# A change to a kernel

A Trainium2 kernel in Tile for eight cores. Each change is traced through the code before it is run; then its result is given, and at the end why.

## The inputs

From the reference program:

~~~python
kernel_name = 'mk_conv_preact_d2_conv_nchw128_r2_6216d5'
~~~

The reference program's inputs, by name, type and shape, before any split over the cores:

~~~text
x: bfloat16 [2, 64, 128, 128]
L0_conv_e0b0c1: bfloat16 [64, 64, 3, 3]
L0_conv_e0b0c2: bfloat16 [64, 64, 3, 3]
L0_conv_e0b1c1: bfloat16 [64, 64, 3, 3]
L0_conv_e0b1c2: bfloat16 [64, 64, 3, 3]
L0_conv_e1b0c1: bfloat16 [64, 64, 3, 3]
L0_conv_e1b0c2: bfloat16 [64, 64, 3, 3]
L0_conv_e1b0ds: bfloat16 [64, 64, 1, 1]
L0_conv_e1b1c1: bfloat16 [64, 64, 3, 3]
L0_conv_e1b1c2: bfloat16 [64, 64, 3, 3]
L0_conv_e2b0c1: bfloat16 [64, 64, 3, 3]
L0_conv_e2b0c2: bfloat16 [64, 64, 3, 3]
L0_conv_e2b0ds: bfloat16 [64, 64, 1, 1]
L0_conv_e2b1c1: bfloat16 [64, 64, 3, 3]
L0_conv_e2b1c2: bfloat16 [64, 64, 3, 3]
L0_conv_dec0w: bfloat16 [64, 64, 2, 2]
L0_conv_dec1w: bfloat16 [64, 64, 2, 2]
L1_conv_w_off: bfloat16 [18, 64, 3, 3]
L1_conv_b_off: bfloat16 [18]
L1_conv_w_def: bfloat16 [64, 64, 3, 3]
~~~

## The kernel

This version passes the check below. Parts that the changes do not touch are left out, as marked.

~~~python
from contextlib import ExitStack
import numpy as np
import concourse.bass as bass
import concourse.tile as tile
from concourse import dve_ops, mybir
from concourse.masks import make_identity
from concourse.replica_groups import get_cc_xor_peer_info
F32 = mybir.dt.float32
BF = mybir.dt.bfloat16
I32 = mybir.dt.int32
U32 = mybir.dt.uint32
AF = mybir.ActivationFunctionType
ALU = mybir.AluOpType
PS = bass.MemoryType.PSUM
BN = float(1.0 / np.sqrt(1.0 + 0.001))
BN2 = BN * BN
BIG = 3.0e38
# ... lines 18 to 23 stand in the diff
WPAIRS = [("e0b0c1", "e0b0c2"), ("e0b1c1", "e0b1c2"), ("e1b0c1", "e2b0c1"),
          ("e1b0c2", "e1b1c1"), ("e1b1c2", "e2b0c2"), ("e2b1c1", "e2b1c2")]
def input_shard_spec():
    return {"x": ("core_a", None, None, None)}
def kernel(tc, ins, outs):
    ET = mybir.EngineType
    with tc.manual_schedule(engines={ET.PE, ET.Activation, ET.DVE, ET.Pool, ET.SP}), ExitStack() as keep:
        _body(tc, ins, outs, keep)
def _body(tc, ins, outs, keep):
    nc = tc.nc
    x, out = ins["x"], outs[0]
    W = lambda n: ins["L0_conv_" + n]
    V, A, P, T = nc.vector, nc.scalar, nc.gpsimd, nc.tensor
    kp = keep.enter_context(tc.sbuf_pool(name="keep", bufs=1))
    conv_pools = ExitStack()
    cp = conv_pools.enter_context(tc.sbuf_pool(name="const", bufs=1))
    ap = conv_pools.enter_context(tc.sbuf_pool(name="act", bufs=1))
    tp = conv_pools.enter_context(tc.sbuf_pool(name="tmp", bufs=2))
    conv_ps = ExitStack()
    pT = conv_ps.enter_context(tc.tile_pool(name="psT", bufs=3, space=PS))
    pC = conv_ps.enter_context(tc.tile_pool(name="psC", bufs=4, space=PS))
    pM = conv_ps.enter_context(tc.tile_pool(name="psM", bufs=1, space=PS))
    xr = ap.tile([128, 20, 128], BF, name="xr")
    x2f = ap.tile([128, 16, 128], BF, name="x2f")
    wn = {}
    def load_pair(a, b, eng):
        t = cp.tile([128, 576], BF, name="wn_" + a)
        eng.dma_start(out=t[0:64, :], in_=W(a).rearrange("o i a b -> o (i a b)"))
        eng.dma_start(out=t[64:128, :], in_=W(b).rearrange("o i a b -> o (i a b)"))
        wn[a] = t
    load_pair(*WPAIRS[0], A)
    load_pair(*WPAIRS[1], nc.sync)
    b_sp = nc.sync.partition_id() % 4
    pid_v = V.partition_id()
    pid_a = A.partition_id()
    def rows_of(start, n):
        return x[0, :, bass.ds(start, n), :].rearrange("c (i p) w -> p c i w", p=2)
    own = nc.sync.snap(b_sp * 32, min_val=0, max_val=96)
    top = nc.sync.snap((b_sp * 32 + 124) % 128, min_val=0, max_val=124)
    bot = nc.sync.snap((b_sp * 32 + 32) % 128, min_val=0, max_val=124)
    for p in range(2):
        nc.sync.dma_start(out=xr[p * 64:(p + 1) * 64, 2:18, :], in_=rows_of(own, 32)[p])
    load_pair(*WPAIRS[2], A)
    load_pair(*WPAIRS[3], nc.sync)
    for p in range(2):
        nc.sync.dma_start(out=xr[p * 64:(p + 1) * 64, 0:2, :], in_=rows_of(top, 4)[p])
        nc.sync.dma_start(out=xr[p * 64:(p + 1) * 64, 18:20, :], in_=rows_of(bot, 4)[p])
    for a, b in WPAIRS[4:]:
        load_pair(a, b, nc.sync)
    wds = cp.tile([128, 64], BF, name="wds")
    nc.sync.dma_start(out=wds[0:64, :], in_=W("e1b0ds").rearrange("o i a b -> o (i a b)"))
    nc.sync.dma_start(out=wds[64:128, :], in_=W("e2b0ds").rearrange("o i a b -> o (i a b)"))
    wdec = cp.tile([128, 2, 256], BF, name="wdec")
    for n in range(2):
        for h in range(2):
            nc.sync.dma_start(out=wdec[h * 64:(h + 1) * 64, n, :], in_=W("dec%dw" % n).rearrange("c o k l -> c (o k l)"))
    wdefn = cp.tile([64, 576], BF, name="wdefn")
    nc.sync.dma_start(out=wdefn[:], in_=ins["L1_conv_w_def"].rearrange("o i a b -> o (i a b)"))
    woffn = cp.tile([32, 576], BF, name="woffn")
    nc.sync.dma_start(out=woffn[0:18, :], in_=ins["L1_conv_w_off"].rearrange("o i a b -> o (i a b)"))
    Lb = kp.tile([128, 64], BF, name="Lb")
    bo = ins["L1_conv_b_off"].rearrange("(k t) -> t k", t=2)
    ident = kp.tile([128, 128], BF, name="ident")
# ... lines 87 to 108 left out
    A.activation(warm[:], epst[:], AF.Sqrt)
# ... lines 110 to 112 left out
    P.affine_select(out=smat[:], in_=smat[:], pattern=[[0, 2], [1, 32], [0, 2]],
                    compare_op=ALU.is_equal, fill=0.0, base=0, channel_multiplier=-1)
# ... lines 115 to 124 left out
    V.tensor_add(out=tmpm[:, 0:1], in0=oh[:, 0:1], in1=oh[:, 4:5])
    V.tensor_add(out=tmpm[:, 1:2], in0=oh[:, 3:4], in1=oh[:, 7:8])
    V.memset(mk[:], 1.0)
    for c0, src in ((0, 0), (2, 1)):
        V.tensor_scalar(out=mk[:, c0:c0 + 1], in0=tmpm[:, src:src + 1], scalar1=-1.0, scalar2=1.0, op0=ALU.mult, op1=ALU.add)
    V.tensor_copy(out=mk[0:64, 1:2], in_=mk[0:64, 0:1])
    V.tensor_copy(out=mk[64:128, 3:4], in_=mk[64:128, 2:3])
    mkc = {}
    for nm, v in (("bn", BN), ("bn2", BN2), ("bn5", BN * BN2 * BN2), ("big", BIG)):
        t = cp.tile([128, 4], F32, name="mk_" + nm)
        V.tensor_scalar(out=t[:], in0=mk[:], scalar1=v, scalar2=None, op0=ALU.mult)
        mkc[nm] = t
    lowm = kp.tile([128, 1], F32, name="lowm")
    V.reduce_sum(out=lowm[:], in_=ident[:].rearrange("p (h j) -> p h j", h=2)[:, :, 18:36], axis=mybir.AxisListType.XY)
    V.tensor_scalar(out=lowm[:], in0=lowm[:], scalar1=-1.0, scalar2=None, op0=ALU.mult)
# ... lines 140 to 142 left out
    V.reduce_sum(out=p16[:], in_=ident[:].rearrange("p (g j) -> p g j", j=16), axis=mybir.AxisListType.X)
    V.reduce_sum(out=m16[:], in_=ident[:].rearrange("p (g j) -> p j g", j=16), axis=mybir.AxisListType.X)
    V.reduce_sum(out=m8[:], in_=ident[:].rearrange("p (a i) -> p i a", i=8), axis=mybir.AxisListType.X)
    lv1 = L1[:].rearrange("p n a k (r o) -> p n a k r o", r=2)
    lv2 = L2[:].rearrange("p n a k (r o) -> p n a k r o", r=2)
    def ev(e, o, i):
        if e is A:
            A.activation(o, i, AF.Copy)
# ... lines 151 to 161 left out
    def prep_parts(pair):
        a = pair[0]
        t = wn[a]
        if a in S1:
            i0 = S1.index(a)
            js = slice(i0, i0 + 2)
# ... lines 168 to 191 left out
    def prep_def(e):
# ... lines 193 to 197 left out
        for h in range(2):
            hp = slice(h * 64, h * 64 + 64)
            for o, i in ((Wp[hp], pdf[hp, h:8:2, :]), (W8[hp, h, :], pdf[hp, 8, :])):
                if e is A:
                    A.activation(o, i, AF.Copy, scale=-1.0)
                else:
                    V.tensor_scalar(out=o, in0=i, scalar1=-1.0, scalar2=None, op0=ALU.mult)
    def prep_off(typ):
        def f(e):
            p = transposed(woffn, 18, typ)
            for rows, a, rout in {0: [(slice(0, 128), 0, 0)], 1: [(slice(0, 128), 1, 1)],
                                  2: [(slice(0, 64), 1, 0), (slice(64, 128), 0, 1)]}[typ]:
# ... lines 210 to 220 left out
    A.activation(mav[:], pm[:], AF.Copy, scale=1.0 / 16)
    A.activation(mav2[:], pm[:], AF.Copy, scale=1.0 / 32768)
    pp = prep_parts(WPAIRS[0])
    pp[0](A), pp[1](V), pp[2](A)
    for f in prep_parts(WPAIRS[1]):
        f(A)
    def to_e2(mv, name):
        V.scalar_tensor_tensor(out=mv[:, 1:2], in0=mv[:, 0:1], scalar=mv[:, 0:1], in1=mv[:, 1:2], op0=ALU.mult, op1=ALU.add)
    img = T.snap((T.partition_id() // 4) * 4, min_val=0, max_val=4)
    def group_stats(slots, n, avg, name):
# ... lines 231 to 233 left out
        V.reduce_sum(out=g[:, 0:2], in_=pm_[:, 0:8 * n].rearrange("p (a b n) -> p b a n", b=2, n=n), axis=mybir.AxisListType.XY)
        V.scalar_tensor_tensor(out=g[:, 2:3], in0=g[:, 0:1], scalar=g[:, 0:1], in1=g[:, 1:2], op0=ALU.mult, op1=ALU.subtract)
        V.tensor_scalar(out=g[:, 2:3], in0=g[:, 2:3], scalar1=0.0, scalar2=None, op0=ALU.min)
        A.activation(g[:, 3:4], g[:, 2:3], AF.Sqrt, bias=epst[:], scale=-1.0)
        V.reciprocal(out=g[:, 1:2], in_=g[:, 3:4])
# ... lines 239 to 241 left out
        V.bn_stats(out=st[:, q, :], in_=xr[:, 2 + 4 * q:6 + 4 * q, :].rearrange("p a b -> p (a b)"))
    mv1 = cp.tile([128, 2], F32, name="mv1")
    V.bn_aggr(out=mv1[:], in_=st[:].rearrange("p a b -> p (a b)"))
# ... lines 245 to 253 left out
    for f in prep_parts(WPAIRS[2]):
        f(A)
    pp3 = prep_parts(WPAIRS[3])
    pp3[0](A)
# ... lines 258 to 260 left out
    V.tensor_scalar(out=rm[:], in0=mk[:, 0:4:2], scalar1=rstd1, scalar2=None, op0=ALU.mult)
    for lo, hi, sc in ((0, 2, rm[:, 0:1]), (2, 6, rstd1), (6, 12, rstd1), (12, 18, rstd1), (18, 20, rm[:, 1:2])):
        V.tensor_scalar(out=X0[:, lo:hi, 1:129], in0=xr[:, lo:hi, :], scalar1=mu1, scalar2=sc, op0=ALU.subtract, op1=ALU.mult)
    pp3[1](A)
    pp3[2](A)
    keep_warm(4)
    code = kp.tile([128, 384], F32, name="code")
# ... lines 268 to 271 left out
    zrow = kp.tile([128, 64], BF, name="zrow")
    s16 = kp.tile([8, 2, 8, 8], F32, name="s16")
    ones = kp.tile([128, 128], F32, name="ones")
    def far_constants():
        ci = cp.tile([128, 384], I32, name="codei")
        P.iota(ci[:], pattern=[[1, 384]], base=1, channel_multiplier=384)
        P.tensor_copy(out=code[:], in_=ci[:])
        xi2 = cp.tile([128, 128], I32, name="xi2")
        P.iota(xi2[:], pattern=[[1, 128]], base=0, channel_multiplier=0)
        P.tensor_copy(out=iox[:], in_=xi2[:])
        P.tensor_tensor(out=pair2[:], in0=ident[:, 0:64], in1=ident[:, 64:128], op=ALU.add)
        P.memset(zrow[:], 0.0)
        P.memset(dyf[:], 0.0)
        P.memset(ones[:], 1.0)
        P.tensor_copy(out=s16[:], in_=ident[0:8, 0:8].unsqueeze(1).unsqueeze(3).to_broadcast([8, 2, 8, 8]))
        def pstt(out, in0, scalar, in1, op0, op1):
            t = cp.tile([128, in0.free_size()], F32, name="pt%d" % len(pts))
            pts.append(t)
# ... lines 290 to 293 left out
        P.tensor_scalar(out=col(0), in0=negq[:], scalar1=-1.0, scalar2=None, op0=ALU.mult)
        P.tensor_scalar(out=col(1), in0=col(0), scalar1=64.0, scalar2=None, op0=ALU.is_ge)
        pstt(out=col(2), in0=col(1), scalar=-64.0, in1=col(0), op0=ALU.mult, op1=ALU.add)
        P.tensor_scalar(out=col(2), in0=col(2), scalar1=36.0, scalar2=None, op0=ALU.subtract)
        P.tensor_scalar(out=col(3), in0=col(2), scalar1=9.0, scalar2=None, op0=ALU.is_ge)
        pstt(out=col(4), in0=col(3), scalar=-9.0, in1=col(2), op0=ALU.mult, op1=ALU.add)
        P.tensor_scalar(out=col(5), in0=col(4), scalar1=3.0, scalar2=None, op0=ALU.is_ge)
        pstt(out=col(5), in0=col(4), scalar=6.0, in1=col(5), op0=ALU.is_ge, op1=ALU.add)
        P.tensor_scalar(out=col(7), in0=col(1), scalar1=-2.0, scalar2=1.0, op0=ALU.mult, op1=ALU.add)
        P.tensor_scalar(out=col(8), in0=col(1), scalar1=39.0, scalar2=2.0, op0=ALU.mult, op1=ALU.subtract)
# ... lines 304 to 310 left out
        P.tensor_copy(out=ipf[:], in_=ip[:])
        off = cp.tile([128, 1], F32, name="roff")
        pstt(out=off[:], in0=col(1), scalar=16.0, in1=col(3), op0=ALU.mult, op1=ALU.add)
        P.tensor_add(out=off[:], in0=off[:], in1=col(5))
        P.tensor_scalar(out=dcon[:, :, 0], in0=ipf[:], scalar1=off[:], scalar2=None, op0=ALU.add)
        P.tensor_scalar(out=dcon[:, :, 1:10], in0=iox[:, 0:9].unsqueeze(1).to_broadcast([128, 9, 9]), scalar1=col(4), scalar2=None, op0=ALU.is_equal)
# ... lines 317 to 324 left out
        P.tensor_sub(out=dif[:], in0=tab[:, 1], in1=tab[:, 0])
        pstt(out=tab[:, 1], in0=dif[:], scalar=col(3), in1=tab[:, 0], op0=ALU.mult, op1=ALU.add)
        chv = dcon[:, :, 10:18].rearrange("p a (c h) -> p a c h", h=2)
        cv = tab[:, 1, 0:36].rearrange("p (a b) -> p a b", b=4)
        P.tensor_scalar(out=chv[:, :, :, 1], in0=cv, scalar1=col(1), scalar2=None, op0=ALU.mult)
        P.tensor_sub(out=chv[:, :, :, 0], in0=cv, in1=chv[:, :, :, 1])
        P.tensor_copy(out=dcon[:, :, 18:22], in_=tab[:, 1, 36:72].rearrange("p (a b) -> p a b", b=4))
        P.tensor_copy(out=dcb[:], in_=dcon[:])
        for h in range(2):
            nc.sync.dma_start(out=rtab[h, 0:162, 384:408].rearrange("(r a) x -> r a x", a=9), in_=dcb[64 * h + 36:64 * h + 54])
        nc.sync.dma_start(out=dtab[0], in_=zrow[0:39, :])
        nc.sync.dma_start(out=dtab[129:131].rearrange("a b c -> (a b) c"), in_=zrow[0:78, :])
    zero(L1[:, 6:8])
    for t in (Lds, L1[:, 8:10], W8, Ldec, Loff, Lb):
        zero(t[:])
    def halo_bufs(buf, w, name):
        own_n = buf.shape[1] - 7
        src = ap.tile([128, 10, 4, w], BF, name=name + "s")
        dst = ap.tile([128, 10, 4, w], BF, name=name + "d")
        zero(src[:])
        for e in (0, 9):
            zero(dst[:, e])
        return buf, w, own_n, src, dst
    halo0 = halo_bufs(F0, 128, "hx0")
    oas = [kp.tile([128, 8, 512], BF, name="oa%d" % i) for i in range(4)]
    fla = kp.tile([128, 8, 1], F32, name="fla")
    for n in range(2):
        for rin in range(2):
            h = slice(rin * 64, rin * 64 + 64)
            for l in range(2):
                P.tensor_copy(out=Ldec[h, n, rin, l, :].rearrange("p (k o) -> p k o", k=2),
                              in_=wdec[h, n, :].rearrange("p (o k l) -> p l k o", k=2, l=2)[:, l])
    E1 = [act_tile(n, 64, "E1_%d" % n) for n in (11, 10, 9, 15)]
    halo1 = halo_bufs(E1[3], 64, "hx1")
    E2 = [act_tile(n, 32, "E2_%d" % n) for n in (7, 6, 5, 4)]
    X2n = act_tile(20, 128, "X2n", kp)
    D0 = ap.tile([128, 8, 64], BF, name="D0")
    rt = kp.tile([128, 9, 128], BF, name="rt")
    rtab = nc.dram_tensor("rtab", [2, 192, 408], BF)
    dtab = nc.dram_tensor("dtab", [131, 39, 64], BF)
    xg = nc.dram_tensor("xg", [128, 8, 2048], BF)
    xp = nc.dram_tensor("xp", [128, PAD + 128 + PAD, 64], BF)
    wd = nc.dram_tensor("wd", [4, 9, 2, 2, 256], BF)
    XT = kp.tile([128, 40, 64], BF, name="XT")
    DT = kp.tile([128, 40, 64], BF, name="DT")
    D2T = kp.tile([128, 40, 64], BF, name="D2T")
    hs = ap.tile([128, 10, 256], BF, name="hs")
    hd = ap.tile([128, 10, 256], BF, name="hd")
    zero(hs[:])
    for e in (0, 9):
        zero(hd[:, e])
    for set_ in range(3):
        for r in range(2):
            nc.sync.dma_start(out=Lb[0:1, set_ * 18 + r * 9:set_ * 18 + r * 9 + 9], in_=bo[1 if set_ < 2 else 0].unsqueeze(0))
    P.memset(Lb[32:33, 0:36], 1.0)
    kxi = cp.tile([65, 12, 3], I32, name="kxi")
    P.iota(kxi[64:65], pattern=[[0, 12], [1, 3]], base=-1, channel_multiplier=0)
    P.tensor_copy(out=Lb[64:65, 0:36], in_=kxi[64:65].rearrange("p a b -> p (a b)"))
    xo = kp.tile([128, 3, 128], BF, name="xo")
    zero(xo[:])
    P.memset(xo[0:1], 1.0)
    P.memset(xo[64:65], 1.0)
    xi = cp.tile([33, 3, 128], I32, name="xi")
    P.iota(xi[32:33], pattern=[[0, 3], [1, 128]], base=0, channel_multiplier=0)
    P.tensor_copy(out=xo[32:33], in_=xi[32:33])
    negqi = cp.tile([128, 1], I32, name="negqi")
    P.iota(negqi[:], pattern=[[0, 1]], base=0, channel_multiplier=-1)
    negq = kp.tile([128, 1], F32, name="negq")
    P.tensor_copy(out=negq[:], in_=negqi[:])
    sv = cp.tile([128, 2, 18], F32, name="sv")
    for h in range(2):
        P.tensor_tensor(out=sv[:, h], in0=ident[:, h * 64:h * 64 + 18], in1=ident[:, h * 64 + 18:h * 64 + 36], op=ALU.add)
    sel = kp.tile([128, 2, 18, 64], BF, name="sel")
    P.tensor_copy(out=sel[:], in_=sv[:].unsqueeze(3).to_broadcast([128, 2, 18, 64]))
# ... lines 399 to 406 stand in the diff
        for i, n in groups:
            ps = pC.tile([128, 512], F32, name="pc")
            pv = ps[:, 0:n * w].rearrange("p (a b) -> p a b", a=n)
            lst = mms(i, n)
            for j, (l, r) in enumerate(lst):
                T.matmul(pv, l, r, start=(j == 0), stop=(j == len(lst) - 1))
            ev_fn(i, n, pv)
            for _ in range(fe):
                fill.pop(0)(V)
    def split(n, g):
        return [(i, min(g, n - i)) for i in range(0, n, g)]
    def mm_s1(ci, src, w):
        return lambda i, n: [(L1[:, ci, a, kx, :], src[:, i + a:i + a + n, kx:kx + w]) for a in range(2) for kx in range(3)]
    def ev_relu(dst, w, scale, masks, off=0):
        key = {BN: "bn", BN2: "bn2", BN * BN2 * BN2: "bn5"}[scale]
        def f(i0, n, pv):
            j = 0
            while j < n:
                if i0 + j in masks:
                    m = masks[i0 + j]
                    A.activation(dst[:, off + i0 + j, 1:w + 1], pv[:, j, :], AF.Relu, scale=mkc[key][:, m:m + 1])
                    j += 1
                    continue
                k = j
                while k < n and i0 + k not in masks:
                    k += 1
                A.activation(dst[:, off + i0 + j:off + i0 + k, 1:w + 1], pv[:, j:k, :], AF.Relu, scale=scale)
                j = k
        return f
    def ev_res(dst, w, res, roff, masks, off=0):
        def f(i0, n, pv):
            j = 0
            while j < n:
                k = j + 1
                s0 = BIG
                if i0 + j in masks:
                    m = masks[i0 + j]
                    s0 = mkc["big"][:, m:m + 1]
                else:
                    while k < n and i0 + k not in masks:
                        k += 1
                V.custom_op(dve_ops.TENSOR_ADD_SAT, out=dst[:, off + i0 + j:off + i0 + k, 1:w + 1], in0=pv[:, j:k, :],
                                    in1=res[:, i0 + j + roff:i0 + k + roff, 1:w + 1], s0=s0, s1=0.0)
                j = k
        return f
    def halo_send(h):
        buf, w, own_n, src, dst = h
        V.tensor_copy(out=src[:, bass.ds(pid_v + 2, 1), :, :], in_=buf[:, own_n:own_n + 4, 1:w + 1].unsqueeze(1))
        V.tensor_copy(out=src[:, bass.ds(pid_v, 1), 0:3, :], in_=buf[:, 4:7, 1:w + 1].unsqueeze(1))
        sf = src[:].rearrange("p a b c -> p a (b c)")
        df = dst[:].rearrange("p a b c -> p a (b c)")
        with tc.collective(replica_groups=GROUPS, shared_outs=[df[:, 1:9]], sems=1) as cc:
            (recv,) = cc.sems
            inc = cc.remote_dma_broadcast_einops(df[:, 1:9], sf[:, 1:9], remote_sem=recv, rearrange="R p S f -> S p R f")
            cc.wait_inc(recv, inc, acquire=[df[:, 1:9]])
    def halo_recv(h):
        buf, w, own_n, src, dst = h
        V.tensor_scalar(out=buf[:, 0:4, 1:w + 1].unsqueeze(1), in0=dst[:, bass.ds(pid_v, 1), :, :], scalar1=mk[:, 0:1], scalar2=None, op0=ALU.mult)
        A.activation(buf[:, own_n + 4:own_n + 7, 1:w + 1].unsqueeze(1), dst[:, bass.ds(pid_a + 2, 1), 0:3, :], AF.Copy, scale=mk[:, 2:3])
    s1i = S1.index
    conv(split(19, 4), 128, mm_s1(s1i("e0b0c1"), X0, 128), ev_relu(H1, 128, BN2, {0: 0, 1: 1, 17: 3, 18: 2}))
    prep_ds(A)
    conv(split(18, 4), 128, mm_s1(s1i("e0b0c2"), H1, 128), ev_res(X1, 128, X0, 1, {0: 0, 17: 2}))
# ... lines 470 to 476 left out
    fill.pop(0)(A)
    fill.pop(0)(A)
    def x2f_part(q):
        V.scalar_tensor_tensor(out=x2f[:, 4 * q:4 * q + 4, :], in0=F0[:, 4 * q + 4:4 * q + 8, 1:129], scalar=BN, in1=xr[:, 4 * q + 2:4 * q + 6, :], op0=ALU.mult, op1=ALU.add)
    def level(net, src, bufs, w, names, ns, halo, fe_in, fe_edge, side):
        hb, y1, h2, o = bufs
# ... lines 483 to 485 left out
        def mm_c2(i, n):
            l = mm_s1(s1i(names[0]), hb, w)(i, n)
            for r in range(2):
                l.append((Lds[:, net, r, :], src[:, 2 * i + 2 + r:2 * i + 2 + r + 2 * n - 1:2, 1:1 + 2 * w:2]))
# ... lines 490 to 512 left out
    fill.pop(0)(A)
# ... lines 514 to 518 left out
    V.tensor_scalar(out=f1s[:], in0=F1[:, 4:12, 1:65], scalar1=BN * BN2, scalar2=None, op0=ALU.mult)
# ... lines 520 to 526 left out
        V.scalar_tensor_tensor(out=D0[:, 4 * h:4 * h + 4], in0=pd0[:, h * 256:h * 256 + 256].rearrange("p (a b) -> p a b", a=4), scalar=0.0, in1=f1s[:, 4 * h:4 * h + 4],
                               op0=ALU.max, op1=ALU.add)
# ... lines 529 to 533 left out
    with tc.collective(replica_groups=GROUPS, shared_outs=[hd[:, 1:9], mvb[:]], sems=2) as cc:
        rows_sem, stat_sem = cc.sems
        for q in (0, 3, 1, 2):
            pd1 = pC.tile([128, 512], F32, name="pc")
            pv = pd1[:].rearrange("p (j r w l) -> p r l j w", j=2, r=2, w=64)
            for j, (r, l) in enumerate(((0, 0), (0, 1), (1, 0), (1, 1))):
                T.matmul(pv[:, r, l], Ldec[:, 1, r, l, :], D0[:, 2 * q:2 * q + 2, :], start=(j == 0), stop=(j == 3), skip_group_check=True)
            xq = x2[:, 4 * q:4 * q + 4, :]
            V.scalar_tensor_tensor(out=xq, in0=pd1[:].rearrange("p (a b) -> p a b", a=4), scalar=0.0, in1=x2f[:, 4 * q:4 * q + 4, :],
                                   op0=ALU.max, op1=ALU.add, accum_out=sums[:, 0, q:q + 1])
            if q == 3:
                V.tensor_copy(out=v2(hs[:, bass.ds(pid_v, 1), :]), in_=x2[:, 0:2, :].unsqueeze(1))
                V.tensor_copy(out=v2(hs[:, bass.ds(pid_v + 2, 1), :]), in_=x2[:, 14:16, :].unsqueeze(1))
                inc_r = cc.remote_dma_broadcast_einops(hd[:, 1:9], hs[:, 1:9], remote_sem=rows_sem, rearrange="R p S f -> S p R f")
            A.activation(sqd[:], xq.rearrange("p a b -> p (a b)"), AF.Square, accum_out=sums[:, 1, q:q + 1])
        prep_def(A)
        keep_warm(6)
        inc_s = cc.remote_dma_broadcast_einops(mvb[:], sums[:].rearrange("p a b -> p (a b)"), remote_sem=stat_sem, repeat="R p f -> S p R f")
        assert not fill
        cc.wait_inc(rows_sem, inc_r, acquire=[hd[:, 1:9]])
        cc.wait_inc(stat_sem, inc_s, acquire=[mvb[:]])
    mu2, rstd2 = group_stats(mvb, 4, mav2, "g2")
    keep_warm(12)
    rm2 = cp.tile([128, 2], F32, name="rm2")
    V.tensor_scalar(out=rm2[:], in0=mk[:, 0:4:2], scalar1=rstd2, scalar2=None, op0=ALU.mult)
    def norm2(lo, hi):
        V.tensor_scalar(out=X2n[:, lo + 2:hi + 2, 1:129], in0=x2[:, lo:hi, :], scalar1=mu2, scalar2=rstd2, op0=ALU.subtract, op1=ALU.mult)
    V.tensor_scalar(out=X2n[:, 0:2, 1:129].unsqueeze(1), in0=v2(hd[:, bass.ds(pid_v, 1), :]), scalar1=mu2, scalar2=rm2[:, 0:1], op0=ALU.subtract, op1=ALU.mult)
    norm2(0, 12)
    norm2(12, 16)
    V.tensor_scalar(out=X2n[:, 18:20, 1:129].unsqueeze(1), in0=v2(hd[:, bass.ds(pid_v + 2, 1), :]), scalar1=mu2, scalar2=rm2[:, 1:2], op0=ALU.subtract, op1=ALU.mult)
    conv_ps.close()
    conv_pools.close()
    wcl = kp.tile([128, 9, 128], BF, name="wcl")
    with (
        tc.tile_pool(name="psX", bufs=2, space=PS) as pX,
        tc.tile_pool(name="psS", bufs=3, space=PS) as pS,
        tc.tile_pool(name="psO", bufs=1, space=PS) as pO,
        tc.sbuf_pool(name="du", bufs=4) as du,
        tc.sbuf_pool(name="dB", bufs=7) as dB,
        tc.sbuf_pool(name="do", bufs=2) as do,
        tc.sbuf_pool(name="dw", bufs=1) as dw,
    ):
        def offsets(i):
            ps = pS.tile([128, 512], F32, name="ps")
            for h in range(2):
                pv = ps[h * 64:h * 64 + 64, 0:384].rearrange("p (a b) -> p a b", a=3)
                T.matmul(pv, Lb[:], xo[:], start=True, stop=False, skip_group_check=True)
            for j, (a, kx) in enumerate([(a, kx) for a in range(2) for kx in range(3)]):
                for h in range(2):
                    pv = ps[h * 64:h * 64 + 64, 0:384].rearrange("p (a b) -> p a b", a=3)
                    p0 = i + a + 1 + 8 * h
                    T.matmul(pv, Loff[:, a, kx, :], X2n[:, p0:p0 + 3, kx:kx + 128], start=False, stop=(j == 5), skip_group_check=True)
            pv = ps[:, 0:384].rearrange("p (a b) -> p a b", a=3)
            hi = do.tile([128, 3, 128], BF, name="hi")
            A.activation(hi[:], pv, AF.Copy)
            V.scalar_tensor_tensor(out=rt[:, i:i + 3, :], in0=hi[:], scalar=lowm[:], in1=pv, op0=ALU.mult, op1=ALU.add)
            V.tensor_scalar(out=wcl[:, i:i + 3], in0=hi[:], scalar1=-1.0, scalar2=1.0, op0=ALU.max, op1=ALU.min)
        def store_w(c0, n, engs):
            i = 0
            for half in range(2):
                for par in range(2):
                    p0 = 2 * c0 + 1 - par
                    r = half * 64 + 36 + par * 9
                    src = wcl[r:r + 9, p0:p0 + 2 * n, :].rearrange("k (c i) x -> k c (i x)", i=2)
# ... lines 599 to 611 stand in the diff
        state = {"a": 0, "po": None, "sent": 0}
        def store_dy():
            for h in range(2):
                nc.sync.dma_start(out=dyf[64 * h:64 * h + 54], in_=rt[64 * h + 36:64 * h + 54].rearrange("r (t a) x -> r t (a x)", t=3))
        def store_rows(h):
            for j in range(3):
                nc.sync.dma_start(out=rtab[h, 0:162, j * 128:j * 128 + 128].rearrange("(r a) x -> r a x", a=9), in_=rt[64 * h + 18 * j:64 * h + 18 * j + 18])
        def pixel_major(j0, n, e):
            px_ = pS.tile([128, 8, 128], BF, name="ps")
            for j in range(n):
                T.transpose(px_[:, j, :], X2n[:, j0 + j, 1:129], ident[:])
            ev(e, XT[:, 2 * j0:2 * j0 + 2 * n, :], px_[:, 0:n, :].rearrange("p a (b c) -> p (a b) c", b=2))
        def pe_rows(c, k, lhs, src):
            t = pX.tile([128, 2, 512], F32, name="px")
            for par in range(2):
                p0 = 2 * c + 1 - par
                for half in range(2):
                    for mh in range(2):
                        o_ap = t[mh * 64:mh * 64 + 64, par, half * 256:half * 256 + 256].rearrange("p (i x) -> p i x", i=2)
                        T.matmul(o_ap, lhs[:, half, par * 9 + k, :], src[:, p0:p0 + 2, :], start=(half == 0), stop=(half == 1), skip_group_check=True)
            return t[:].rearrange("p a b -> p (a b)")
        def hat(c, k, tt, B):
            A.activation(tt, pe_rows(c, k, sel, rt), AF.Abs, bias=negq[:])
            V.tensor_scalar(out=B[:, 0, :], in0=tt, scalar1=1.0, scalar2=1.0, op0=ALU.min, op1=ALU.subtract)
# ... lines 636 to 671 stand in the diff
                base = (1 - yy % 2) * 512 + (yy // 2) * 128
                for n, (j, rows, sh) in enumerate(tiles):
                    for m, (k, half) in enumerate(cols):
                        r = 4 * c + yy + 16 * half + k // 3 - 1 + 4 + sh
                        T.matmul(ps[m * 64:m * 64 + 64, yy * 128:(yy + 1) * 128], rows[:, r], Bs[c, k][:, j, base + half * 256:base + half * 256 + 128],
                                 start=(yy == 0 and n == 0), stop=(yy == 3 and n == len(tiles) - 1), skip_group_check=True)
            S = du.tile([128, 512], BF, name="S")
            used = slice(0, 64 * len(cols))
            ev(e, S[used], ps[used])
            return S
        near = [(0, XT, 0), (1, D2T, 0), (2, DT, -1)]
        def weigh(po, ks, S, first, last=False):
            for half in range(2):
                o = po[half * 64:half * 64 + 64, :]
                if len(ks) == 2:
                    T.matmul(o, Wp[:, ks[0] // 2, :], S[half][:], start=first, stop=last, skip_group_check=True)
                else:
                    T.matmul(o, W8[:, half, :], S[0][:], start=first, stop=last, skip_group_check=True)
        def stage_w(v):
            c, ks = steps[v]
            if ks[0] == 0:
                state["po"] = pO.tile([128, 512], F32, name="po")
            po = state["po"]
            done = len(ks) == 1
            if done:
                add_x2(c, po)
                if c not in accs:
                    add_slots(c, po, False)
            weigh(po, ks, Ss[v], ks[0] == 0, done)
# ... lines 701 to 711 stand in the diff
                    pov = po[half * 64:half * 64 + 64, :].rearrange("p (i e x) -> p e i x", i=2, e=2)[:, par]
                    T.matmul(pov, ident[:, par * 64:par * 64 + 64], x2[:, 2 * c + 8 * half:2 * c + 8 * half + 2, :],
                             start=False, stop=False, skip_group_check=True)
        def add_slots(c, po, alone):
            T.matmul(po[:], farl[:, c].rearrange("s h o -> s (h o)"), farr[:].rearrange("s y x -> s (y x)"), start=alone, stop=alone, skip_group_check=True)
        def late_slots(c):
            po = pS.tile([128, 512], F32, name="ps")
            add_slots(c, po, True)
            V.tensor_add(out=obs[c][:], in0=po[:], in1=accs[c][:])
        def send_chunk(c, every=False):
            oa = oas[c]
            if every:
                with tc.collective(replica_groups=GROUPS, shared_outs=[oa[:]], sems=1) as cc:
                    (recv,) = cc.sems
                    inc = cc.remote_dma_broadcast_einops(oa[:], obs[c][:], remote_sem=recv, repeat="R p f -> S p R f")
                    cc.wait_inc(recv, inc, acquire=[oa[:]])
            else:
                cc = state["cc"]
                recv = cc.sems[1 + c]
                for arm in tc.SwitchCoreId([mybir.EngineType.Pool], n=128):
                    rank = arm.logical % 8
                    to = lambda r: get_cc_xor_peer_info(arm.logical - rank + r, r, node_id_4=arm.node_id_4)
                    first = to(rank)
                    cc.remote_dma(oa[:, rank, :], obs[c][:], remote_sem=recv, pid=first.peer_pid,
                                  routing_id=first.peer_routing_id, dma_engine_mask=first.peer_dma_mask)
                    if rank == 0:
                        cc.wait_inc(recv, sum(bin(to(r).peer_dma_mask).count("1") for r in range(8)), acquire=[oa[:]])
            for half in range(2):
                for im in range(2):
                    dst = out[im].rearrange("o (b h c r) w -> h c o b (r w)", b=4, h=2, c=4)[half, c]
                    (A if c == 3 and im else nc.sync).dma_start(out=dst, in_=oa[half * 64:half * 64 + 64, im * 4:im * 4 + 4, :])
        obs = [dw.tile([128, 512], BF, name="ob%d" % c) for c in range(4)]
        accs = {c: dw.tile([128, 512], F32, name="acc%d" % c) for c in range(2)}
        farl = dw.tile([64, 4, 2, 64], BF, name="farl")
        farr = dw.tile([64, 4, 128], BF, name="farr")
        fs = dw.tile([128, 24], F32, name="fs")
        fi = dw.tile([128, 8], I32, name="fi")
        flag = dw.tile([1, 1], I32, name="flag")
        f = lambda j: fs[:, j:j + 1]
        g1 = dw.tile([128, 408], BF, name="g1")
        g2 = dw.tile([128, 64], BF, name="g2")
        eqx = dw.tile([128, 128], BF, name="eqx")
        CODE, X, PX, TF, GT, Q, DD, DY, E, R, F1_, LO, HI = range(13)
        ab = dw.tile([128, 384], BF, name="ab")
        key = dw.tile([128, 384], F32, name="key")
        def far_abs():
            A.activation(ab[:], dyf[:], AF.Abs)
        def far_keys():
            V.scalar_tensor_tensor(out=key[:], in0=ab[:], scalar=1.0, in1=code[:], op0=ALU.is_gt, op1=ALU.mult)
        def far_max():
            k8 = dw.tile([128, 8], F32, name="k8")
            V.max(out=k8[:], in_=key[:])
            kx = dw.tile([128, 16, 8], F32, name="kx")
            V.tensor_tensor(out=kx[:], in0=k8[:].unsqueeze(1).to_broadcast([128, 16, 8]), in1=m16[:].unsqueeze(2).to_broadcast([128, 16, 8]), op=ALU.mult)
            return kx
        def far_groups(kx):
            pt = pS.tile([128, 512], F32, name="ps")
            T.matmul(pt[0:8, 0:128], p16[:], kx[:].rearrange("p j i -> p (j i)"), start=True, stop=True)
            s8 = dw.tile([8, 8], F32, name="s8")
            V.max(out=s8[:], in_=pt[0:8, 0:128])
            return s8
        def far_decode(s8):
            pt = pS.tile([128, 512], F32, name="ps")
            T.matmul(pt[:, 0:8], s16[:].rearrange("g h a i -> g (h a i)"), s8[:], start=True, stop=True)
            k8s = dw.tile([128, 8], F32, name="k8s")
            V.scalar_tensor_tensor(out=k8s[:], in0=pt[:, 0:8], scalar=1.0, in1=m8[:], op0=ALU.mult, op1=ALU.mult, accum_out=f(CODE))
# ... lines 778 to 784 left out
        jk = dw.tile([128, 3, 128], BF, name="jk")
        def far_pick():
            for j, o in ((2, DY), (0, HI), (1, LO)):
                V.scalar_tensor_tensor(out=jk[:, j], in0=g1[:, j * 128:j * 128 + 128], scalar=1.0, in1=eqx[:], op0=ALU.mult, op1=ALU.mult, accum_out=f(o))
        def far_weights():
            V.scalar_tensor_tensor(out=f(PX), in0=f(HI), scalar=0.5, in1=f(LO), op0=ALU.add, op1=ALU.add)
            V.scalar_tensor_tensor(out=f(GT), in0=f(DY), scalar=-1.0, in1=f(DY), op0=ALU.mult, op1=ALU.max)
            V.tensor_scalar(out=f(PX), in0=f(PX), scalar1=-0.5, scalar2=128.5, op0=ALU.max, op1=ALU.min)
            V.tensor_scalar(out=f(R), in0=f(DY), scalar1=0.0, scalar2=3.0, op0=ALU.is_gt, op1=ALU.mult)
# ... lines 794 to 796 left out
            V.scalar_tensor_tensor(out=fi[:, 4:5], in0=f(TF), scalar=39.0, in1=f(R), op0=ALU.mult, op1=ALU.add)
            V.tensor_sub(out=f(Q), in0=f(PX), in1=f(TF))
            V.tensor_sub(out=f(E), in0=f(DY), in1=f(DD))
            V.tensor_scalar(out=f(Q), in0=f(Q), scalar1=pcol[:, 7:8], scalar2=0.5, op0=ALU.mult, op1=ALU.subtract)
            V.tensor_scalar(out=f(GT), in0=f(GT), scalar1=2.0, scalar2=0.0, op0=ALU.subtract, op1=ALU.max)
            V.tensor_mul(out=f(E), in0=f(E), in1=f(Q))
            V.scalar_tensor_tensor(out=f(F1_), in0=f(CODE), scalar=m8[:, 7:8], in1=f(GT), op0=ALU.mult, op1=ALU.add)
        def far_gather2():
            P.indirect_dma_start(g2[:], None, dtab[:, :, :].rearrange("a b c -> (a b) c"), bass.IndirectOffsetOnAxis(ap=fi[:, 4:5], axis=0))
        def far_values():
            vx = dw.tile([128, 9, 64], BF, name="vx")
            V.scalar_tensor_tensor(out=vx[:], in0=g2[:].unsqueeze(1).to_broadcast([128, 9, 64]), scalar=f(E),
                                   in1=g1[:, 385:394].unsqueeze(2).to_broadcast([128, 9, 64]), op0=ALU.mult, op1=ALU.mult)
            return vx
        def far_rhs():
            V.tensor_tensor(out=farr[:], in0=eqx[0:64].unsqueeze(1).to_broadcast([64, 4, 128]),
                            in1=g1[0:64, 402:406].unsqueeze(2).to_broadcast([64, 4, 128]), op=ALU.mult)
        def far_project(vx):
# ... lines 815 to 819 left out
            vt = dw.tile([128, 5, 64], BF, name="vt")
            A.activation(vt[:, 0:4].rearrange("p a b -> p (a b)"), pt[:, 0:256], AF.Copy)
            A.activation(vt[0:64, 4], pt[0:64, 256:320], AF.Copy)
            return vt
        def far_out(vt):
# ... lines 825 to 828 left out
            V.scalar_tensor_tensor(out=farl[:].rearrange("s c h o -> s (c h) o"), in0=pt[0:64, 0:64].unsqueeze(1).to_broadcast([64, 8, 64]), scalar=fs[0:64, DD:DD + 1],
                                   in1=g1[0:64, 394:402].unsqueeze(2).to_broadcast([64, 8, 64]), op0=ALU.mult, op1=ALU.mult)
        def share_flag():
            cc = state["cc"]
# ... lines 833 to 840 left out
        def general_loop():
            fl = nc.values_load(flag[0:1, 0:1], min_val=0, max_val=1)
            with tc.If(fl > 0):
# ... lines 844 to 848 left out
                for r in range(4):
                    nc.sync.dma_start(out=xp[:, PAD + 32 * r:PAD + 32 * r + 32, :].rearrange("p a b -> p (a b)").unsqueeze(1), in_=xg[:, bass.ds(img_s + r, 1), :])
                for r in (0, PAD + 128):
                    nc.sync.dma_start(out=xp[:, r:r + PAD, :], in_=zrow[:].unsqueeze(1).to_broadcast([128, PAD, 64]))
                mx = dw.tile([128, 4], F32, name="mx")
                V.tensor_reduce(out=mx[:, 0:1], in_=dyf[:], op=ALU.max, axis=mybir.AxisListType.X, apply_absolute_value=True)
                idf = dw.tile([128, 128], F32, name="idf")
                V.tensor_scalar(out=idf[:], in0=ident[:], scalar1=mx[:, 0:1], scalar2=None, op0=ALU.mult)
                pt = pS.tile([128, 512], F32, name="ps")
                T.matmul(pt[0:1, 0:128], ones[:, 0:1], idf[:], start=True, stop=True)
                V.tensor_reduce(out=mx[0:1, 1:2], in_=pt[0:1, 0:128], op=ALU.max, axis=mybir.AxisListType.X)
                ji = dw.tile([1, 1], I32, name="ji")
                V.tensor_scalar(out=ji[:], in0=mx[0:1, 1:2], scalar1=1.0, scalar2=131.0, op0=ALU.add, op1=ALU.min)
                jt = dw.tile([128, 1], F32, name="jt")
                V.memset(jt[:], 0.0)
                fb = oas[2][:].rearrange("p a b -> p (a b)").bitcast(F32).rearrange("p (c x) -> p c x", c=4)
                V.memset(fb, 0.0)
                wj = dw.tile([128, 2, 9, 128], BF, name="wj")
                xw = dw.tile([128, 40, 64], BF, name="xw")
                dj = dw.tile([128, 2, 39, 64], BF, name="dj")
                nj = nc.values_load(ji[0:1, 0:1], min_val=1, max_val=132)
                with tc.For_i(1, nj, 1) as j:
                    V.tensor_scalar(out=jt[:], in0=jt[:], scalar1=1.0, scalar2=None, op0=ALU.add)
                    V.tensor_scalar(out=wj[:, 0], in0=rt[:], scalar1=jt[:], scalar2=0.0, op0=ALU.subtract, op1=ALU.max)
                    V.tensor_scalar(out=wj[:, 0], in0=wj[:, 0], scalar1=1.0, scalar2=None, op0=ALU.min)
                    V.tensor_scalar(out=wj[:, 1], in0=rt[:], scalar1=jt[:], scalar2=0.0, op0=ALU.add, op1=ALU.min)
                    V.tensor_scalar(out=wj[:, 1], in0=wj[:, 1], scalar1=-1.0, scalar2=None, op0=ALU.max)
                    for sg in range(2):
                        r0 = nc.sync.snap((nc.sync.partition_id() % 4) * 32 + (PAD - 4) + (j if sg == 0 else 0 - j), min_val=0, max_val=2 * PAD + 128 - 40)
                        nc.sync.dma_start(out=xw[:], in_=xp[:, bass.ds(r0, 40), :])
                        V.tensor_sub(out=dj[:, sg], in0=xw[:, 1:40, :], in1=xw[:, 0:39, :])
                    for c in range(4):
                        Bj = {}
                        far = [(1, dj[:, 0], 0), (2, dj[:, 1], -1)]
                        for cc_, ks in steps[5 * c:5 * c + 5]:
                            for k in ks:
                                tt = du.tile([128, 1024], BF, name="tt")
                                Bj[c, k] = dB.tile([128, 3, 1024], BF, name="B")
                                hat(c, k, tt[:], Bj[c, k])
                                pe_weights(c, k, Bj[c, k], wj)
                            if len(ks) == 2:
                                S = [samples(c, [(ks[0], h), (ks[1], h)], far, Bj) for h in range(2)]
                            else:
                                S = [samples(c, [(8, 0), (8, 1)], far, Bj)]
                            po = pS.tile([128, 512], F32, name="ps")
                            weigh(po, ks, S, True, True)
                            V.tensor_add(out=fb[:, c], in0=fb[:, c], in1=po[:])
                for c in range(4):
                    V.tensor_add(out=obs[c][:], in0=obs[c][:], in1=fb[:, c])
                for c in range(4):
                    send_chunk(c, every=True)
        def near_weights(c, k, B):
            V.tensor_tensor(out=B[:, 2, :], in0=pe_rows(c, k, selw, wcl), in1=B[:, 0, :], op=ALU.mult)
        def sub_rows2(*rs):
            for r0, r1 in rs:
                V.tensor_sub(out=D2T[:, r0:r1, :], in0=DT[:, r0:r1, :], in1=DT[:, r0 - 1:r1 - 1, :])
        def sub_rows(*rs):
            for r0, r1 in rs:
                V.tensor_sub(out=DT[:, r0:r1, :], in0=XT[:, r0 + 1:r1 + 1, :], in1=XT[:, r0:r1, :])
        def first_hat(k):
            tt = du.tile([128, 1024], BF, name="tt")
            Bs[0, k] = dB.tile([128, 3, 1024], BF, name="B")
# ... lines 911 to 917 stand in the diff
        near_weights(0, 0, Bs[0, 0])
        offsets(3)
        first_hat(1)
        near_weights(0, 1, Bs[0, 1])
        offsets(6)
        sub_rows((2, 9), (18, 25))
        positive(Bs[0, 0])
        sub_rows2((3, 9), (19, 25))
        positive(Bs[0, 1])
        state["a"] = NPE
        stage_a()
        pixel_major(16, 4, A)
# ... lines 930 to 940 stand in the diff
                sub_rows((0, 2), (9, 18), (25, 39))
                nc.sync.dma_start(out=dtab[1:129].rearrange("q a b -> q (a b)"), in_=DT[:, 0:39].rearrange("p a b -> p (a b)"))
            elif v == 1:
                far_abs()
            elif v == 2:
                sub_rows2((9, 19), (25, 39))
            elif v == 3:
                far_keys()
            elif v == 4:
# ... lines 950 to 977 stand in the diff
        with tc.collective(replica_groups=GROUPS, shared_outs=[fla[:]] + [t[:] for t in oas], sems=5) as state["cc"]:
            for v, (c, ks) in enumerate(steps):
                stage_a()
# ... lines 981 to 987 stand in the diff
                if v:
                    stage_w(v - 1)
                far_step(v)
            stage_w(len(steps) - 1)
            send_chunk(3)
        general_loop()
~~~

## The check

Each version is built for the chip and then run in the instruction-level simulator with its race detector on. The run must end, and the outputs must be finite and agree with the reference within bounds. A version can fail by a data race, a semaphore race, a deadlock, NaN or inf, wrong values, a read of memory that it has not written, or a refusal by the build. The simulator fills memory that was never written with NaN and refuses most reads of bytes that still belong to an earlier tile. Tile gives a tile its slot at its first write; tiles of one tag take their slots in the order in which the code first writes them, while other ready work may be reordered; a deadlock over slots is found when the kernel is built.

## Change 1, to the kernel above

~~~diff
--- before.py
+++ after.py
@@ -18,6 +18,9 @@
 GROUPS = [list(range(8))]
 PAD = 136
 RNE = 12582912.0
+AHEAD = 7
+POOLW = 512
+SV = (4, 8, 10, 13, 16)
 NPE = 2
 S1 = ["e0b0c1", "e0b0c2", "e0b1c1", "e0b1c2", "e1b0c2", "e1b1c1", "e1b1c2", "e2b0c2", "e2b1c1", "e2b1c2"]
 S2 = ["e1b0c1", "e2b0c1"]
@@ -399,8 +402,6 @@
     selw = kp.tile([128, 2, 18, 64], BF, name="selw")
     P.tensor_copy(out=selw[:], in_=ident[:].rearrange("p (h j) -> p h j", h=2)[:, :, 36:54].unsqueeze(3).to_broadcast([128, 2, 18, 64]))
     far_constants()
-    plib = cp.tile([128, 64], BF, name="plib")
-    P.partition_broadcast(plib[:], zrow[0:1, :])
     fill = []
     fill += prep_parts(WPAIRS[4]) + prep_parts(WPAIRS[5]) + [prep_off(0), prep_off(1), prep_off(2)]
     def conv(groups, w, mms, ev_fn, fe=0):
@@ -599,13 +600,6 @@
                     dst = wd[c0:c0 + n, :, par, half, :].rearrange("c k x -> k c x")
                     engs[i % len(engs)].dma_start(out=dst, in_=src)
                     i += 1
-        wbs = []
-        for c in range(4):
-            wb = dw.tile([65, 3, 1024], BF, name="wb%d" % c)
-            wbs.append(wb)
-        def load_w(c):
-            for g in range(3):
-                nc.sync.dma_start(out=wbs[c][32 * g:32 * g + 1], in_=wd[c, 3 * g:3 * g + 3].rearrange("k a h x -> k (a h x)").unsqueeze(0))
         steps = [(c, ks) for c in range(4) for ks in ((0, 1), (2, 3), (4, 5), (6, 7), (8,))]
         taps = [(c, k) for c, ks in steps for k in ks]
         Bs, Ss = {}, {}
@@ -636,36 +630,34 @@
         def pe_weights(c, k, B, w):
             for sg in range(2):
                 V.tensor_tensor(out=B[:, 1 + sg, :], in0=pe_rows(c, k, selw, w[:, sg]), in1=B[:, 0, :], op=ALU.mult)
-        def prefetch(*ts):
-            for c, k in ts:
-                wbc = du.tile([128, 1024], BF, name="wbd", bufs=3)
-                nc.sync.dma_start(out=wbc[:], in_=wd[c, k].rearrange("a h x -> (a h x)").unsqueeze(0).to_broadcast([128, 1024]))
-                wbd[c, k] = wbc
         wbd = {}
+        def prefetch(t):
+            if t < len(taps):
+                c, k = taps[t]
+                wbd[c, k] = du.tile([128, 1024], BF, name="wbd", bufs=AHEAD + 2)
+                nc.sync.dma_start(out=wbd[c, k][:], in_=wd[c, k].rearrange("a h x -> (a h x)").unsqueeze(0).to_broadcast([128, 1024]))
         def weights(t):
             c, k = taps[t]
             B = Bs[c, k]
-            V.tensor_tensor(out=B[:, 2, :], in0=wbd[c, k][:], in1=B[:, 0, :], op=ALU.mult)
+            for e, h in ((P, slice(0, POOLW)), (V, slice(POOLW, 1024))):
+                e.tensor_tensor(out=B[:, 2, h], in0=wbd[c, k][:, h], in1=B[:, 0, h], op=ALU.mult)
         def positive(B):
             V.tensor_scalar(out=B[:, 1, :], in0=B[:, 2, :], scalar1=0.0, scalar2=None, op0=ALU.min)
         def stage_a():
             a = state["a"]
-            if a > len(taps):
+            if a > len(taps) + 1:
                 return
             state["a"] = a + 1
-            if a > NPE:
+            prefetch(a + AHEAD)
+            if NPE < a <= len(taps):
                 weights(a - 1)
             if a < len(taps):
                 c, k = taps[a]
                 tt = du.tile([128, 1024], BF, name="tt")
                 Bs[c, k] = dB.tile([128, 3, 1024], BF, name="B")
                 hat(c, k, tt[:], Bs[c, k])
-                if (c, k) not in wbd:
-                    wbc = du.tile([128, 1024], BF, name="wbc")
-                    P.partition_broadcast(wbc[:], wbs[c][32 * (k // 3):32 * (k // 3) + 1, k % 3, :])
-                    wbd[c, k] = wbc
-            if a > NPE:
-                positive(Bs[taps[a - 1]][:])
+            if a >= NPE + 2:
+                positive(Bs[taps[a - 2]][:])
         def samples(c, cols, tiles, Bs, e=A):
             ps = pS.tile([128, 512], F32, name="ps")
             for yy in range(4):
@@ -701,11 +693,8 @@
             if done:
                 if c in accs:
                     A.activation(accs[c][:], po[:], AF.Copy)
-                elif c < 3:
+                else:
                     A.activation(obs[c][:], po[:], AF.Copy)
-                else:
-                    A.activation(obs[c][:, 0:256], po[:, 0:256], AF.Copy)
-                    V.tensor_copy(out=obs[c][:, 256:512], in_=po[:, 256:512])
         def add_x2(c, po):
             for half in range(2):
                 for par in range(2):
@@ -911,7 +900,8 @@
             hat(0, k, tt[:], Bs[0, k])
         offsets(0)
         store_w(0, 1, [nc.sync, P])
-        load_w(0)
+        for t in range(NPE, 9):
+            prefetch(t)
         pixel_major(0, 8, A)
         first_hat(0)
         pixel_major(8, 8, A)
@@ -930,11 +920,8 @@
         stage_a()
         store_dy()
         store_w(1, 3, [nc.sync])
-        load_w(1)
         store_rows(0)
         store_rows(1)
-        load_w(2)
-        load_w(3)
         far_state = {}
         def far_step(v):
             if v == 0:
@@ -950,28 +937,26 @@
                 far_state["k"] = far_max()
             elif v == 5:
                 far_state["g"] = far_groups(far_state["k"])
-                prefetch((1, 8), (2, 0), (2, 1))
             elif v == 6:
                 far_decode(far_state["g"])
+            elif v == 7:
                 far_gather1()
-            elif v == 8:
+            elif v == 9:
                 far_pick()
-                prefetch((2, 4), (2, 5), (2, 6))
-            elif v == 9:
                 far_weights()
+            elif v == 10:
                 far_gather2()
                 share_flag()
-            elif v == 11:
+            elif v == 12:
                 far_state["x"] = far_values()
-            elif v == 12:
+            elif v == 13:
                 far_rhs()
                 far_state["v"] = far_project(far_state["x"])
                 far_flag()
-            elif v == 13:
+            elif v == 14:
                 far_out(far_state["v"])
-            elif v == 14:
+            elif v == 15:
                 late_slots(0)
-            elif v == 15:
                 late_slots(1)
             elif 16 <= v < 19:
                 send_chunk(v - 16)
@@ -981,7 +966,7 @@
                 if len(ks) == 2:
                     s0 = samples(c, [(ks[0], 0), (ks[1], 0)], near, Bs)
                     stage_a()
-                    s1 = samples(c, [(ks[0], 1), (ks[1], 1)], near, Bs)
+                    s1 = samples(c, [(ks[0], 1), (ks[1], 1)], near, Bs, V if v in SV else A)
                     Ss[v] = (s0, s1)
                 else:
                     Ss[v] = (samples(c, [(ks[0], 0), (ks[0], 1)], near, Bs),)
~~~

### Trace

1. The hunks, in order.
 - Constants `AHEAD = 7`, `POOLW = 512` and `SV` are added.
 - `plib` and its `partition_broadcast` go.
 - The `wbs` tiles and `load_w` go.
 - `prefetch` now takes a tap number and loads a `wbd` tile (tag `wbd`, 9 slots) from DRAM `wd`.
 - `weights` splits its product between Pool and Vector.
 - `stage_a` prefetches tap a+7 and runs `positive` one tap later. The `wbc` broadcast goes.
 - `stage_w` evacuates chunk 3 with one ScalarE copy.
 - `load_w(0)` becomes `prefetch(2)` to `prefetch(8)`, and the other three `load_w` calls go.
 - `far_step` cases are renumbered.
 - The second `samples` of the steps in `SV` is evacuated by V.

2. Space. Four `wb` tiles of 3*1024*2 = 6144 bytes per partition leave, which is 24576 bytes. Tag `wbd` grows from 3 to 9 slots of 2048, plus 12288, and `wbc` with the pool's 4 slots of 2048 leaves, minus 8192. The sum falls by 20480 bytes, and `plib` also goes. PSUM tags do not change.

3. Pool operands. `e.tensor_tensor(out=B[:, 2, h], in0=wbd[c, k][:, h], in1=B[:, 0, h], op=ALU.mult)` with e = P reads and writes SBUF bf16 tiles only. The Trainium skill's PSUM page bars GpSimd from PSUM, and no operand lies there. The halves 0:512 and 512:1024 are disjoint, and each engine's product depends on `hat`'s `B[:, 0, :]`. `positive` reads both halves of row 2 and writes row 1, so it takes a dependency on both writers. Legal.

4. Does the delayed `positive` still come before its readers? `state["a"] = NPE` gives a = 2. Two `stage_a()` calls stand before the loop (a = 2, 3), then one per step plus one more inside each pair step.
 - In step 0 the first call has a = 4: `weights(3)`, hat of tap 4, `positive` of tap 2. Taps 0 and 1 got theirs by the explicit `positive(Bs[0, 0])` and `positive(Bs[0, 1])`.
 - In step 1 (taps 2, 3) the calls before `samples` had a = 5, with `positive(3)`, and a = 6, with `positive(4)`.
 - In general, a step whose first tap is n sees a = n+4, hence `positive(n+2)`, before its samples. Taps n and n+1 are covered.
 - At the end a = 36 runs `weights(35)` and `positive(34)`, and a = 37 runs `positive(35)`. Calls with a = 38 and 39 return at `if a > len(taps) + 1`.
 Is `weights(2)` run? At a = 3, by `NPE < a`. At a = 2 no weights run, and `a >= NPE + 2` first holds at 4. The order holds.

5. Slots of `dB`, 7 buffers. Tap 6 is written at a = 6 in step 1, as the seventh tile (0 to 6). Tap 7, at a = 7 between the two samples of step 1, takes the slot of tap 0, whose readers are step 0's samples, all earlier in program order. The pace stays at 9 taps per 9 calls in a chunk. No cycle.

6. Slots of `wbd`, 9 buffers. Taps 2 to 8 take seven, a = 2 takes an eighth for tap 9, and a = 3 a ninth for tap 10. At a = 4, tap 11 needs the slot of tap 2, last read by `weights(2)` at a = 3, already issued. Tap t+9 always follows `weights(t)` by one call. No cycle. Taps 0 and 1 use `near_weights`, not `wbd`, so their absence is covered.

7. Who writes the bytes of `wd` before each prefetch reads them? `wd` is a DRAM tensor `[4, 9, 2, 2, 256]`, and its only printed writer is `store_w`, with `dst = wd[c0:c0 + n, :, par, half, :]`.
 - `store_w(0, 1, [nc.sync, P])` writes chunk 0 only: all nine taps, both parities, both halves. Its source rows of `wcl`, p0 = 1 or 0, two rows each, come from `offsets(0)`. So `prefetch(2)` to `prefetch(8)`, reading `wd[0, 2]` to `wd[0, 8]`, follow their writer.
 - The first `stage_a()` has a = 2 and calls `prefetch(a + AHEAD)` = `prefetch(9)`. `taps[9]` is (1, 0), because chunk 0 has nine taps. The load is `in_=wd[c, k]` = `wd[1, 0]`.
 - In the printed order this call comes right after `state["a"] = NPE` and before `pixel_major(16, 4, A)`. The next `stage_a()` (a = 3) calls `prefetch(10)`, reading `wd[1, 1]`. Only then come `store_dy()` and `store_w(1, 3, [nc.sync])`, which writes chunks 1 to 3.
 So both loads stand ahead of the only writer of `wd[1]`.

8. Could any scheduling move the store ahead of those loads? Dependencies are taken from the order of the code, so the later `store_w` becomes a write after read, which must follow the loads. Both the loads and that store are also issued on `nc.sync`, loads first. The Trainium skill's DMA page says two DMAs through one engine are ordered by the completion semaphore alone, so the queue gives no help here either; a swap would in any case break the recorded order. Before the change, chunk 1's weights came by `load_w(1)`, placed after `store_w(1, 3, ...)`; removing it removed that order. The reads of `wd[1, 0]` and `wd[1, 1]` meet DRAM bytes nobody has written.

9. Are the bytes used? `weights(9)` at a = 10 and `weights(10)` at a = 11 multiply `wbd[1, 0]` and `wbd[1, 1]` into `B[:, 2, :]`, which `samples` of step 5 feeds to the matmuls. Taps from 11 on are prefetched at a = 4 and later, inside the loop, after `store_w(1, 3, ...)`. Exactly two taps are hit.

10. The remaining places. `far_gather2` at v = 10 precedes `far_values` at 12. `far_out` at 14 precedes `stage_w(14)` at v = 15, which reads `farl` for chunk 2. `late_slots(0)` and `late_slots(1)` at 15 follow `accs[1]`, written by `stage_w(9)` at v = 10, and precede `send_chunk(0)` at 16. The V evacuations read a PSUM tile, which VectorE may do; the non-A branch of `ev` is left out. `wbd` initialisation still stands before its use.

11. Weighing: the loads of `wd[1, 0]` and `wd[1, 1]` come before the store of chunk 1 on every schedule. They are the first fault met, as a read of memory never written. The NaN fill would carry into the products if the read itself went unflagged, so a NaN verdict is the nearest alternative. The forecast is a failure by reading unwritten DRAM.

Verdict before the run: it reads memory that it has not written, or goes out of bounds (chance of passing: 4 in 100).

### Result

The version produced NaN or inf.

~~~text
concourse.bass_interp.WorkerFailure: Worker process crashed during simulation: 1 (exit code 1), 2 (exit code 1), 3 (exit code 1), 4 (exit code 1), 5 (exit code 1), 6 (exit code 1), 7 (exit code 1), 8 (exit code 1)
Worker 1 raised bass_rust.NonfiniteError: wd has 131072 nan elements, 100%
(The other workers' errors are in this exception's `raised`, and on stderr.)
~~~

## Trying a fix

Step 7 found this fault: `prefetch(9)` and `prefetch(10)` precede `store_w(1, 3, [nc.sync])`. The message's 131072 elements are 128 * 1024, one broadcast load of a tap, and 100% NaN in `wd` fits the never-stored `wd[1, 0]`. The repair has to store chunk 1 before the first `stage_a()`.

~~~diff
--- before.py
+++ after.py
@@ -915,4 +915,5 @@
         sub_rows2((3, 9), (19, 25))
         positive(Bs[0, 1])
+        store_w(1, 3, [nc.sync])
         state["a"] = NPE
         stage_a()
@@ -920,5 +921,4 @@
         stage_a()
         store_dy()
-        store_w(1, 3, [nc.sync])
         store_rows(0)
         store_rows(1)
~~~

The moved store reads `wcl` rows 2 to 8, all written by `offsets(0)`, `offsets(3)` and `offsets(6)`, which stand before it. Taps 9 and up then read after their writer. No tile is added and the nine `wbd` slots keep their order, so no new wait cycle appears. The remaining risk is a second fault in the Pool half of `weights`, the Vector evacuations or the renumbered far steps, which the early crash would have hidden. Chance of passing: 85 in 100.

The patched version passed the check.

The run confirms the moved store and shows no further fault behind the first; the patched version was not run on a chip. It cures the fault. "has to store chunk 1 before the first `stage_a()`" is too strong: each prefetch needs only the store of its own bytes before it, so `prefetch(9)` and `prefetch(10)` could also have been held back until after `store_w(1, 3, [nc.sync])`. The prefetches of taps 9 and 10 now also queue on `nc.sync` behind the stores of chunks 2 and 3, which neither tap reads.

## Why change 1 failed

The rule is that a load must stand in the code after the store that fills its bytes, because Tile takes dependencies from code order: placed before, it reads DRAM never written. The check fills such memory with NaN. In the passing kernel `load_w(1)` stood after `store_w(1, 3, [nc.sync])`, and that protected chunk 1.

On a chip the harm is real, though not run: `weights(9)` and `weights(10)` would multiply leftover DRAM bytes into `B[:, 2, :]`, and from there into the outputs of chunk 1.

The trace in hindsight. Step 7 decided it, and the cause was right. The run reported it as NaN, which step 11 ranked as the nearest alternative behind a flagged read of unwritten memory.

Three details need correcting, and nothing turns on them. Step 4 ends with calls at a = 38 and 39, but the early return stands before `state["a"] = a + 1`, so both last calls have a = 38. Step 8 gives all of chunk 1's old weights to `load_w(1)`, but tap (1, 8) was taken by `prefetch((1, 8), (2, 0), (2, 1))`; taps (1, 0) and (1, 1) did come by `load_w(1)`. Step 8 also says that the queue gives no help. Within one ring a later write does come after an earlier read; what is missing is order across the engines over which the packets may be spread.

Step 10 left `ev` open because its other branch is left out. The patched version passes with the V evacuations, the Pool and Vector split, the late `positive` and the renumbered far steps unchanged.

To carry over. When a prefetch distance replaces loads placed after a store, take the first calls by hand, turn call number plus distance into the address read, and check that the store of that address comes earlier in the code.
